# A change to a kernel

A Trainium2 kernel in Tile for eight cores. Each change is traced through the code before it is run; then its result is given, and at the end why.

## The inputs

From the reference program:

~~~python
kernel_name = 'mk_sandwich_d1_jaxref_r4_2a57c9'
_drawn_inputs = setup_float32
def setup_float32(seed: int=0):
    np.random.seed(seed)
    _w = jnp.asarray
    def _L0_attn_setup():
        import math
        import jax, jax.numpy as jnp
        import numpy as np
        NUM_HEAD = 16
        BLOCK_SIZE = 512
        def get_slopes(n):
            def pow2(n):
                start = 2 ** (-2 ** (-(math.log2(n) - 3)))
                return [start * start ** i for i in range(n)]
            if math.log2(n).is_integer():
                return pow2(n)
            c = 2 ** math.floor(math.log2(n))
            return pow2(c) + get_slopes(2 * c)[0::2][:n - c]
        key = jax.random.key(0)
        ks = jax.random.split(key, 5)
        B, T, C = (4, 512, 256)
        x = jax.random.normal(ks[0], (B, T, C), dtype=jnp.float32)
        Wq = 0.02 * jax.random.normal(ks[1], (C, C), dtype=jnp.float32)
        Wk = 0.02 * jax.random.normal(ks[2], (C, C), dtype=jnp.float32)
        Wv = 0.02 * jax.random.normal(ks[3], (C, C), dtype=jnp.float32)
        Wo = 0.02 * jax.random.normal(ks[4], (C, C), dtype=jnp.float32)
        return {'x': x, 'Wq': Wq, 'Wk': Wk, 'Wv': Wv, 'Wo': Wo}
    _L0_attn_in = _L0_attn_setup()
    def _L0_ffn_setup():
        import jax, jax.numpy as jnp
        import numpy as np
        B, S, H, I, E, TOP_K = (1, 512, 256, 512, 8, 2)
        key = jax.random.key(0)
        ks = jax.random.split(key, 6)
        x = jax.random.normal(ks[0], (B, S, H), dtype=jnp.float32)
        Wr = jax.random.normal(ks[1], (H, E), dtype=jnp.float32) * (1.0 / np.sqrt(H))
        br = jnp.zeros((E,), dtype=jnp.float32)
        W1 = jax.random.normal(ks[2], (E, H, I), dtype=jnp.float32) * (1.0 / np.sqrt(H))
        W3 = jax.random.normal(ks[3], (E, H, I), dtype=jnp.float32) * (1.0 / np.sqrt(H))
        W2 = jax.random.normal(ks[4], (E, I, H), dtype=jnp.float32) * (1.0 / np.sqrt(I))
        return {'x': x, 'Wr': Wr, 'br': br, 'W1': W1, 'W3': W3, 'W2': W2}
    _L0_ffn_in = _L0_ffn_setup()
    _d = {'L0_attn_x': _L0_attn_in['x'], 'L0_attn_Wq': _L0_attn_in['Wq'], 'L0_attn_Wk': _L0_attn_in['Wk'], 'L0_attn_Wv': _L0_attn_in['Wv'], 'L0_attn_Wo': _L0_attn_in['Wo'], 'L0_ffn_Wr': _L0_ffn_in['Wr'], 'L0_ffn_br': _L0_ffn_in['br'], 'L0_ffn_W1': _L0_ffn_in['W1'], 'L0_ffn_W3': _L0_ffn_in['W3'], 'L0_ffn_W2': _L0_ffn_in['W2']}
    _x0 = _d['L0_attn_x']
    _d['L0_attn_x'] = jax.random.normal(jax.random.fold_in(jax.random.key(0), 1), (1, 4096, 256), dtype=_x0.dtype)
    del _x0
    return _d
def setup_float32(seed=0):
    import zlib
    import numpy as np
    out = dict(_drawn_inputs(seed))
    spreads = {'L0_ffn_br': (0.0, 0.1)}
    factors = {}
    for name, (base, spread) in spreads.items():
        noise = np.random.default_rng([zlib.crc32(name.encode()), seed]).standard_normal(out[name].shape)
        drawn = base * np.exp(spread * noise) if base else spread * noise
        out[name] = jnp.asarray(drawn.astype(out[name].dtype))
    for name, factor in factors.items():
        out[name] = (out[name] * factor).astype(out[name].dtype)
    return out
def setup_inputs():
    return {k: jnp.asarray(v).astype(jnp.bfloat16) for k, v in setup_float32(0).items()}
~~~

## The kernel

This version passes the check below.

~~~python
import math
import ml_dtypes
import numpy as np
import concourse.bass as bass
from concourse import mybir
F32 = mybir.dt.float32
F16 = mybir.dt.float16
BF16 = mybir.dt.bfloat16
U32 = mybir.dt.uint32
ALU = mybir.AluOpType
ACTF = mybir.ActivationFunctionType
AX = mybir.AxisListType
NH, HD, T, C, E, I = 16, 16, 4096, 256, 8, 512
NQ = T // 8
SLOPES = [2.0 ** (-0.5 * (h + 1)) for h in range(NH)]
VS = 1.0 / 16.0
BMAX = 2.0
WIN = 2 * BMAX + 12.0
VG = 4 * 4 * (HD + 1)
VF = VG + 8
CF = C + 8
ORDER = (1, 0, 3, 2)
WAFTER = 6
BUDGET = 1
KR = 28
def input_shard_spec():
    return {}
def _pieces(v):
    out = []
    v = np.asarray(v, np.float64)
    for _ in range(3):
        p = v.astype(np.float32).astype(ml_dtypes.bfloat16)
        out.append(p)
        v = v - p.astype(np.float64)
    return out
def _tables():
    j = np.arange(T)
    jl = j % 64
    jh = j - jl
    kb = np.ones((12, T), ml_dtypes.bfloat16)
    for i in range(3):
        kb[3 + 2 * i] = jh
        kb[4 + 2 * i] = jl
    qb = np.zeros((4, 9, 4, NQ), ml_dtypes.bfloat16)
    t = np.arange(NQ)
    for g in range(4):
        for hq in range(4):
            s = SLOPES[4 * g + hq]
            for i, p in enumerate(_pieces(-s * 8 * t)):
                qb[hq, i, g] = p
            for i, p in enumerate(_pieces(s)):
                qb[hq, 3 + 2 * i, g] = p
                qb[hq, 4 + 2 * i, g] = p
    mask = np.zeros((8, 128, 128), ml_dtypes.bfloat16)
    sel = np.zeros((128, 16), ml_dtypes.bfloat16)
    p = np.arange(128)
    for hq in range(4):
        for u in range(16):
            sel[32 * hq + u, u] = 1
            for c in range(8):
                mask[c, 32 * hq + u] = np.where(p > 8 * u + c, -1e30, 0.0)
    cen = np.eye(C) - 1.0 / C
    blk = np.zeros((128, 32), ml_dtypes.bfloat16)
    for hq in range(4):
        blk[32 * hq : 32 * hq + 32, 8 * hq : 8 * hq + 8] = 1
    far = (np.arange(1024)[None, :] - 8 * p[:, None]).astype(np.float16)
    return kb, qb, mask, sel, cen.astype(ml_dtypes.bfloat16), blk, far
def _pieces_of(a, h, windowed):
    n = NQ
    if windowed:
        n = 16 + math.ceil(WIN / SLOPES[h] / 8)
    bins, cur, used = [], [], 0
    for kc in range(8 * a + 8):
        q0 = max(0, 16 * kc - 128 * a)
        q1 = min(128, 16 * kc + n - 128 * a)
        while q1 > q0:
            room = 512 - used
            if room == 0 or (kc >= 8 * a and q0 == 16 * kc - 128 * a and room < 16):
                bins.append((h, cur, used))
                cur, used = [], 0
                continue
            w = min(room, q1 - q0)
            cur.append((kc, q0, q0 + w, used))
            used += w
            q0 += w
    bins.append((h, cur, used))
    return bins
def _slots(a, windowed):
    slots, rest = [], {r: [] for r in range(4)}
    def pair(todo):
        used = []
        while True:
            left = sorted((r for r in todo if todo[r]), key=lambda r: (-len(todo[r]), r))
            if len(left) < 2:
                break
            fresh = [r for r in left if r not in used]
            two = fresh[:2] if len(fresh) >= 2 else left[:2]
            slots.append([todo[r].pop(0) for r in two])
            used = two if len(fresh) >= 2 and not used else []
    for g in (3, 2, 1, 0):
        todo = {r: [] for r in range(4)}
        for r in range(4):
            for h, cur, used in _pieces_of(a, 4 * g + r, windowed):
                (todo if used >= 480 else rest)[r].append(([(h, cur)], used))
        pair(todo)
        for r in range(4):
            rest[r] += todo[r]
    for r in range(4):
        banks = []
        for heads, used in sorted(rest[r], key=lambda b: -b[1]):
            k = next((k for k in range(len(banks)) if banks[k][1] + used <= 512), None)
            if k is None:
                banks.append((heads, used))
            else:
                more, off = banks[k]
                more = more + [(h, [(kc, q0, q1, o + off) for kc, q0, q1, o in cur]) for h, cur in heads]
                banks[k] = (more, off + used)
        rest[r] = banks
    pair(rest)
    slots += [[one] for r in range(4) for one in rest[r]]
    return slots
def _runs(starts):
    out, i = [], 0
    while i < len(starts):
        if i + 1 == len(starts):
            out.append((starts[i], 16, 1))
            break
        step, k = starts[i + 1] - starts[i], 2
        while i + k < len(starts) and starts[i + k] - starts[i + k - 1] == step:
            k += 1
        out.append((starts[i], step, k))
        i += k
    return out
def kernel(tc, ins, outs):
    nc = tc.nc
    x, wq, wk, wv, wo = (ins["L0_attn_" + n] for n in ("x", "Wq", "Wk", "Wv", "Wo"))
    wr, br, w1, w3, w2 = (ins["L0_ffn_" + n] for n in ("Wr", "br", "W1", "W3", "W2"))
    out = outs[0]
    groups = [list(range(8))]
    kb_np, qb_np, mask_np, sel_np, cen_np, blk_np, far_np = _tables()
    kb_d = nc.inline_tensor(kb_np, name="kbias")
    qb_d = nc.inline_tensor(qb_np, name="qbias")
    mask_d = nc.inline_tensor(mask_np, name="cmask")
    sel_d = nc.inline_tensor(sel_np, name="csel")
    cen_d = nc.inline_tensor(cen_np, name="ccen")
    blk_d = nc.inline_tensor(blk_np, name="cblk")
    far_d = nc.inline_tensor(far_np, name="cfar")
    idb_d = nc.inline_tensor(np.eye(128).astype(ml_dtypes.bfloat16), name="idb")
    id16_d = nc.inline_tensor(np.eye(128, dtype=np.float16), name="id16")
    id32_d = nc.inline_tensor(np.eye(128, dtype=np.float32), name="id32")
    iota_d = nc.inline_tensor(np.tile(np.arange(8, dtype=np.float32), (128, 1)), name="iota8")
    core_d = nc.inline_tensor(np.broadcast_to(np.arange(8, dtype=np.float32)[:, None, None], (8, 128, 1)).copy(), name="corec")
    pid = nc.sync.partition_id()
    from contextlib import ExitStack
    with ExitStack() as st:
        st.enter_context(tc.manual_schedule(engines={mybir.EngineType.PE, mybir.EngineType.Activation, mybir.EngineType.DVE}))
        cst = st.enter_context(tc.sbuf_pool(name="cst", bufs=1))
        wkp = st.enter_context(tc.sbuf_pool(name="wkp", bufs=3))
        pp = st.enter_context(tc.sbuf_pool(name="pp", bufs=6))
        early = ExitStack()
        stp = early.enter_context(tc.sbuf_pool(name="stp", bufs=1))
        sps = st.enter_context(tc.psum_pool(name="sps", bufs=2))
        ops = st.enter_context(tc.psum_pool(name="ops", bufs=1))
        gps = st.enter_context(tc.psum_pool(name="gps", bufs=2))
        def misc(shape, dt):
            return gps.tile(shape, dt, name="gu", tag="gu")
        xf = x[:, :, :].rearrange("o t d -> (o t) d")
        xk = stp.tile([128, 4, C], BF16, name="xk")
        xq = cst.tile([128, 4, C], BF16, name="xq")
        nc.sync.dma_start(
            out=xk[:], in_=xf.rearrange("(r i p) d -> r p i d", r=8, i=4)[bass.ds(pid, 1)].rearrange("o p i d -> (o p) i d")
        )
        wk_s = stp.tile([128, 2, C], BF16, name="wk_s")
        wv_s = stp.tile([128, 2, C], BF16, name="wv_s")
        wq_s = stp.tile([128, 2, C], BF16, name="wq_s")
        wo_s = cst.tile([128, 2, C], BF16, name="wo_s")
        cen = stp.tile([128, 2, C], BF16, name="cen")
        idb = cst.tile([128, 128], BF16, name="idbs")
        id16 = cst.tile([128, 128], F16, name="id16s")
        id32 = cst.tile([128, 128], F32, name="id32s")
        nc.scalar.dma_start(out=wk_s[:], in_=wk[:, :].rearrange("(k p) m -> p k m", p=128))
        nc.scalar.dma_start(out=cen[:], in_=cen_d[:, :].rearrange("(k p) m -> p k m", p=128))
        nc.scalar.dma_start(out=idb[:], in_=idb_d[:, :])
        nc.gpsimd.dma_start(out=wq_s[:], in_=wq[:, :].rearrange("(k p) m -> p k m", p=128))
        nc.gpsimd.dma_start(out=wv_s[:], in_=wv[:, :].rearrange("(k p) m -> p k m", p=128))
        nc.sync.dma_start(
            out=xq[:], in_=xf.rearrange("(a p r) d -> r p a d", a=4, p=128)[bass.ds(pid, 1)].rearrange("o p a d -> (o p) a d")
        )
        blk = stp.tile([128, 32], BF16, name="blk")
        warm = cst.tile([1, 8], F32, name="warm")
        nc.vector.memset(warm[:], 0.0)
        nc.scalar.activation(warm[:], warm[:], ACTF.Exp)
        kall = cst.tile([128, 4, T], BF16, name="kall")
        vall = cst.tile([128, 4, 8, VF], F16, name="vall")
        qb = stp.tile([128, 4, NQ], BF16, name="qb")
        mhalf = cst.tile([128, 8], F32, name="mhalf")
        nc.gpsimd.memset(mhalf[:], -0.5)
        nc.gpsimd.memset(qb[:], 0.0)
        for hq in range(4):
            nc.sync.dma_start(out=kall[32 * hq + 16 : 32 * hq + 28, 3, :], in_=kb_d[:, :])
        def key_bias(hq):
            nc.sync.dma_start(
                out=kall[32 * hq + 16 : 32 * hq + 28, 0:3, :], in_=kb_d[:, :].unsqueeze(1).to_broadcast([12, 3, T])
            )
        key_bias(0)
        key_bias(1)
        for hq in range(4):
            nc.sync.dma_start(out=qb[32 * hq + 16 : 32 * hq + 25, :, :], in_=qb_d[hq])
        key_bias(2)
        key_bias(3)
        sel = cst.tile([128, 16], BF16, name="sel")
        nc.sync.dma_start(out=sel[:], in_=sel_d[:, :])
        mask = cst.tile([128, 128], BF16, name="mask")
        nc.sync.dma_start(out=mask[:], in_=mask_d[bass.ds(pid, 1), :, :].rearrange("o p u -> (o p) u"))
        core = cst.tile([128, 1], F32, name="core")
        nc.sync.dma_start(out=core[:], in_=core_d[bass.ds(pid, 1), :, :].rearrange("o p u -> (o p) u"))
        nc.sync.dma_start(out=blk[:], in_=blk_d[:, :])
        nc.sync.dma_start(out=wo_s[:], in_=wo[:, :].rearrange("(k p) m -> p k m", p=128))
        nc.sync.dma_start(out=id32[:], in_=id32_d[:, :])
        nc.sync.dma_start(out=id16[:], in_=id16_d[:, :])
        iota8 = cst.tile([128, 8], F32, name="iota8s")
        nc.sync.dma_start(out=iota8[:], in_=iota_d[:, :])
        wr_s = cst.tile([128, 2, E], BF16, name="wr_s")
        nc.sync.dma_start(out=wr_s[:], in_=wr[:, :].rearrange("(k p) m -> p k m", p=128))
        br_s = cst.tile([128, E], BF16, name="br_s")
        nc.sync.dma_start(out=br_s[:], in_=br.rearrange("(o e) -> o e", o=1).to_broadcast([128, E]))
        w1_s = cst.tile([128, E, 2, I], BF16, name="w1_s")
        w3_s = cst.tile([128, E, 2, I], BF16, name="w3_s")
        w2_s = cst.tile([128, E, 4, C], BF16, name="w2_s")
        one16 = cst.tile([1, 512], F16, name="one16")
        ones1 = cst.tile([128, 1], F16, name="ones1")
        wkp_s = stp.tile([128, 2, NH, 32], F16, name="wkp_s")
        wqp_s = stp.tile([128, 2, NH, 32], F16, name="wqp_s")
        wvp_s = stp.tile([128, 2, C], F16, name="wvp_s")
        nc.vector.memset(wkp_s[:], 0.0)
        nc.vector.memset(wqp_s[:], 0.0)
        nc.vector.memset(one16[:], 0.0)
        nc.vector.memset(ones1[:], 1.0)
        vloc = stp.tile([128, 4, VF], F16, name="vloc")
        nc.gpsimd.memset(vloc[:], 1.0)
        vl4 = vloc[:, :, 0:VG].rearrange("p g (i h d) -> p g i h d", i=4, h=4)
        va = vall[:, :, :, 0:VG].rearrange("p g r (i h d) -> p g r i h d", i=4, h=4)
        def centred(w, dst, padded):
            ps = sps.tile([128, 2, 512], F32, name="sp", tag="sp")
            for mb in range(2):
                for k in range(2):
                    nc.tensor.matmul(ps[:, mb, 0:C], lhsT=cen[:, k, 128 * mb : 128 * mb + 128], rhs=w[:, k, :], start=k == 0, stop=k == 1)
            if padded:
                nc.scalar.mul(dst[:, :, :, 0:HD], ps[:, :, 0:C].rearrange("p k (h d) -> p k h d", h=NH), 16.0)
            else:
                nc.scalar.mul(dst[:], ps[:, :, 0:C], 16.0)
        def rstd(mv, eps, name, n=1):
            ve = wkp.tile([128, n], F32, name="ve", tag="ve")
            nc.vector.tensor_scalar_add(ve[:], mv[:, :, 1], eps)
            r = wkp.tile([128, n], F32, name="rs", tag="rs")
            nc.gpsimd.tensor_tensor(r[:], ve[:], mhalf[:, 0:n], ALU.pow)
            return r
        def turn(xt, name):
            xT = stp.tile([128, 2, NQ], BF16, name="xT" + name)
            for k in range(2):
                tp = misc([128, NQ], BF16)
                for i in range(4):
                    nc.tensor.transpose(tp[:, 128 * i : 128 * i + 128], xt[:, i, 128 * k : 128 * k + 128], idb[:])
                nc.scalar.copy(xT[:, k, :], tp[:])
            return xT
        def stats(xt, mv):
            s6 = wkp.tile([128, 4, 6], F32, name="s64", tag="s64")
            for i in range(4):
                nc.vector.bn_stats(s6[:, i, :], xt[:, i, :])
            for i in range(4):
                nc.vector.bn_aggr(mv[:, i, :], s6[:, i, :])
        def halves(r, name):
            hl = wkp.tile([128, 2, 4], BF16, name="hl" + name)
            nc.vector.tensor_copy(hl[:, 0, :], r[:])
            nc.vector.tensor_tensor(hl[:, 1, :], r[:], hl[:, 0, :], ALU.subtract)
            return hl
        def along(hl, rb):
            for i in range(4):
                for u in range(2):
                    nc.tensor.matmul(
                        rb[:, 128 * i : 128 * i + 128], lhsT=hl[:, u, i : i + 1].to_broadcast([128, 128]), rhs=idb[:],
                        start=u == 0, stop=u == 1,
                    )
        def proj_mm(w, xT, g, ps):
            for k in range(2):
                nc.tensor.matmul(ps, lhsT=w[:, k, 4 * g : 4 * g + 4, :], rhs=xT[:, k, :], start=k == 0, stop=k == 1)
        def scale(dst, ps, sc, rb):
            nc.vector.scalar_tensor_tensor(dst, ps, sc, rb[:], ALU.mult, ALU.mult)
        def norm2(sq, g, ps):
            nc.tensor.matmul(ps[32 * g : 32 * g + 32, :], lhsT=blk[:], rhs=sq[:], start=True, stop=True, tile_position=(0, 32 * g))
        kloc = stp.tile([128, 4, NQ], BF16, name="kloc")
        qraw = stp.tile([128, 4, NQ], BF16, name="qraw")
        qh = cst.tile([128, 4, NQ], BF16, name="qh")
        mvk = wkp.tile([128, 4, 2], F32, name="mvk")
        mvq = wkp.tile([128, 4, 2], F32, name="mvq")
        heat = misc([128, 512], F32)
        for _ in range(4):
            nc.tensor.matmul(
                heat[:], lhsT=wkp_s[:, 0, 0:4, :], rhs=wkp_s[:, 0].rearrange("p h r -> p (h r)"), start=True, stop=True
            )
        centred(wk_s, wkp_s, True)
        xkT = turn(xk, "k")
        stats(xk, mvk)
        rk = rstd(mvk, 1e-5, "k", 4)
        k3 = ops.tile([128, NQ], F32, name="k3ps", tag="o")
        proj_mm(wkp_s, xkT, 3, k3[:])
        centred(wq_s, wqp_s, True)
        k3s = stp.tile([128, NQ], F32, name="raw", tag="raw")
        nc.scalar.copy(k3s[:], k3[:])
        xqT = turn(xq, "q")
        stats(xq, mvq)
        ka = sps.tile([128, 2, 512], F32, name="sp", tag="sp")
        proj_mm(wkp_s, xkT, 2, ka[:, 0, :])
        hlk = halves(rk, "k")
        rv = wkp.tile([128, 4], F32, name="rv")
        nc.vector.tensor_scalar_mul(rv[:], rk[:], VS / 16)
        rbk = ops.tile([128, NQ], F32, name="rbk", tag="y")
        along(hlk, rbk)
        rq = rstd(mvq, 1e-5, "q", 4)
        scale(kloc[:, 3, :], k3s[:], 1 / 16, rbk)
        centred(wv_s, wvp_s, False)
        q3 = ops.tile([128, NQ], F32, name="q3ps", tag="o")
        proj_mm(wqp_s, xqT, 3, q3[:])
        hlq = halves(rq, "q")
        q3s = stp.tile([128, NQ], F32, name="raw", tag="raw")
        nc.scalar.copy(q3s[:], q3[:])
        rbq = misc([128, NQ], F32)
        along(hlq, rbq)
        rbks = stp.tile([128, NQ], F32, name="rbks")
        nc.scalar.copy(rbks[:], rbk[:])
        proj_mm(wkp_s, xkT, 1, ka[:, 1, :])
        scale(qraw[:, 3, :], q3s[:], 1 / 64, rbq)
        nc.vector.tensor_tensor(qh[:, 3, :], qraw[:, 3, :], qb[:, 3, :], ALU.add)
        scale(kloc[:, 2, :], ka[:, 0, :], 1 / 16, rbks)
        vps = []
        for i2 in range(2):
            if i2 == 0:
                ps = misc([128, 2, C], F32)[:]
            else:
                ps = sps.tile([128, 2, 512], F32, name="sp", tag="sp")[:, 0, :].rearrange("p (b c) -> p b c", b=2)
            for b in range(2):
                for k in range(2):
                    nc.tensor.matmul(
                        ps[:, b, :], lhsT=xkT[:, k, 128 * (2 * i2 + b) : 128 * (2 * i2 + b) + 128], rhs=wvp_s[:, k, :],
                        start=k == 0, stop=k == 1,
                    )
            vps.append(ps)
        rbqs = stp.tile([128, NQ], F32, name="rbqs")
        for i in range(4):
            src = vps[i // 2][:, i % 2, :].rearrange("p (g h d) -> p g h d", g=4, h=4)
            nc.scalar.mul(vl4[:, :, i, :, 0:HD], src, rv[:, i : i + 1])
        nc.scalar.copy(rbqs[:], rbq[:])
        k0 = ops.tile([128, NQ], F32, name="k0ps", tag="o")
        proj_mm(wkp_s, xkT, 0, k0[:])
        q2 = ops.tile([128, NQ], F32, name="q2ps", tag="y")
        proj_mm(wqp_s, xqT, 2, q2[:])
        q1 = misc([128, NQ], F32)
        proj_mm(wqp_s, xqT, 1, q1[:])
        q0 = misc([128, NQ], F32)
        proj_mm(wqp_s, xqT, 0, q0[:])
        scale(kloc[:, 1, :], ka[:, 1, :], 1 / 16, rbks)
        scale(kloc[:, 0, :], k0[:], 1 / 16, rbks)
        for g, ps in ((2, q2), (1, q1), (0, q0)):
            scale(qraw[:, g, :], ps[:], 1 / 64, rbqs)
            nc.vector.tensor_tensor(qh[:, g, :], qraw[:, g, :], qb[:, g, :], ALU.add)
        def largest(src, eng, ps):
            sqs = []
            for g in (3, 2, 1, 0):
                sq = stp.tile([128, NQ], BF16, name="sq", tag="sq", bufs=4)
                eng.tensor_tensor(sq[:], src[:, g, :], src[:, g, :], ALU.mult)
                sqs.append((g, sq))
            for g, sq in sqs:
                yield None
                norm2(sq, g, ps)
            mx = wkp.tile([128, 1], F32, name="n2mx")
            nc.vector.reduce_max(mx[:], ps[:], axis=AX.X)
            yield mx
        def key_norms():
            for kmx in largest(kloc, nc.vector, ops.tile([128, NQ], F32, name="nk", tag="y")):
                yield
            nc.vector.tensor_scalar_min(vloc[:, 0, VG : VG + 1], kmx[:], 60000.0)
        steps = [(a, slot) for a in ORDER for slot in _slots(a, True)]
        sc, ex = {}, {}
        def open_o():
            o_ps = ops.tile([128, 4, 128], F32, name="o_ps", tag="o")
            hold["o"] += 1
            nc.tensor.matmul(o_ps[:].rearrange("p g q -> p (g q)"), lhsT=one16[0:1, 0:128], rhs=one16[:], start=True, stop=False, skip_group_check=True)
            return o_ps
        def scores(a, slots):
            outs, work, late = [], [], []
            for i, slot in enumerate(slots):
                s_ps = sps.tile([128, 2, 512], F32, name="sp", tag="sp")
                mine = []
                for b, (heads, used) in enumerate(slot):
                    for h, cur in heads:
                        for kc, q0, q1, off in cur:
                            mine.append((sum(w[1] == b for w in mine), b, 32 * (h % 4), h // 4, kc, q0, q1, off))
                        runs = _runs([off for kc, q0, _, off in cur if q0 == 16 * kc - 128 * a])
                        late += [(sum(w[2] == b and w[1] == i for w in late), i, b, 32 * (h % 4), run) for run in runs]
                outs.append((s_ps, mine))
                work += [(w[0], i, w[1], w[2:], s_ps) for w in mine]
            for n, i, b, (r, g, kc, q0, q1, off), s_ps in sorted(work, key=lambda w: w[:3]):
                nc.tensor.matmul(
                    s_ps[:, b, off : off + q1 - q0],
                    lhsT=kall[r : r + KR, g, 128 * kc : 128 * kc + 128],
                    rhs=qh[r : r + KR, g, 128 * a + q0 : 128 * a + q1],
                    start=n == 0, stop=False, skip_group_check=True,
                )
            for n, i, b, r, (s0, step, cnt) in sorted(late, key=lambda w: w[:3]):
                v = outs[i][0][:, b, s0 : s0 + 16]
                m = sel[r : r + 32, :]
                if cnt > 1:
                    v = bass.AP(v.tensor, v.offset, [list(v.ap[0]), [step, cnt], [1, 16]])
                    m = m.unsqueeze(1).to_broadcast([32, cnt, 16])
                nc.tensor.matmul(v, lhsT=mask[r : r + 32, :], rhs=m, start=False, stop=False, skip_group_check=True)
            return outs
        def expo(slot, s_ps):
            p_sb = pp.tile([128, 2, 512], F16, name="p_sb", tag="p")
            useds = [used for _, used in slot]
            lo = min(useds)
            first = nc.scalar.activation(p_sb[:, 0 : len(slot), 0:lo], s_ps[:, 0 : len(slot), 0:lo], ACTF.Exp)
            for b, u in enumerate(useds):
                if u > lo:
                    nc.scalar.activation(p_sb[:, b, lo:u], s_ps[:, b, lo:u], ACTF.Exp)
            return p_sb, first
        def weigh(o_ps, todo):
            jobs = sorted(((w[0], i, w[1], w, p_sb) for i, (work, p_sb) in enumerate(todo) for w in work), key=lambda j: j[:3])
            jobs = [j[3:] for j in jobs]
            for (n, b, r, g, kc, q0, q1, off), p_sb in jobs:
                nc.tensor.matmul(
                    o_ps[r : r + HD + 1, g, q0:q1],
                    lhsT=va[:, g, kc // 4, kc % 4, r // 32, :],
                    rhs=p_sb[:, b, off : off + q1 - q0],
                    start=False, stop=False, skip_group_check=True, tile_position=(0, r),
                )
        flag = cst.tile([128, 1], F32, name="flag")
        def check_bound():
            for qmx in largest(qraw, nc.gpsimd, misc([128, NQ], F32)):
                yield
            kmx = wkp.tile([128, 1], F32, name="kmxa")
            nc.vector.reduce_max(kmx[:], vall[:, 0, :, VG : VG + 1].rearrange("p r o -> p (r o)"), axis=AX.X)
            nc.vector.tensor_tensor(qmx[:], qmx[:], kmx[:], ALU.mult)
            over = wkp.tile([128, 1], F16, name="over")
            nc.vector.tensor_scalar(over[:], qmx[:], BMAX * BMAX * 0.97, None, ALU.is_gt)
            for _ in range(3):
                yield
            fl = misc([128, 1], F32)
            nc.tensor.matmul(fl[:], lhsT=over[:].to_broadcast([128, 128]), rhs=ones1[:], start=True, stop=True)
            nc.vector.tensor_copy(flag[:], fl[:])
            early.close()
            late = st.enter_context(tc.sbuf_pool(name="late", bufs=1))
            hold["first"] = late.tile([128, 8, CF], BF16, name="first")
            hold["gath"] = late.tile([128, 3, 8, C], BF16, name="gath")
        def load_experts(after):
            for e in range(E):
                for d, w, k in ((w1_s, w1, "(k p) i -> p k i"), (w3_s, w3, "(k p) i -> p k i"), (w2_s, w2, "(k p) i -> p k i")):
                    one = nc.sync.dma_start(out=d[:, e], in_=w[e, :, :].rearrange(k, p=128))
                    tc.add_manual_dep(
                        one.ins, after.ins.name,
                        mybir.DependencyInfo(mybir.DependencyClass.Sync, mybir.DependencyReason.DATA),
                        reason="the expert weights follow the keys and values",
                    )
        x1s, x2ts, cws = {}, {}, {}
        hold = {"o": 0, "tail": False}
        def row_max(a):
            far = wkp.tile([128, 1024], F16, name="far", bufs=1)
            nc.sync.dma_start(out=far[:], in_=far_d[:, :])
            farm = wkp.tile([128, 1024], BF16, name="farm", bufs=1)
            nc.vector.tensor_scalar(farm[:], far[:], core[:], -1e30, ALU.is_gt, ALU.mult)
            m = wkp.tile([128, NH], F32, name="rmx")
            for h in range(NH):
                r, g = 32 * (h % 4), h // 4
                mj = wkp.tile([128, 8], F32, name="mj")
                for j in range(a + 1):
                    ps = sps.tile([128, 2, 512], F32, name="sp", tag="sp")
                    for b in range(2):
                        k0 = 1024 * j + 512 * b
                        nc.tensor.matmul(
                            ps[:, b, :], lhsT=qh[r : r + KR, g, 128 * a : 128 * a + 128], rhs=kall[r : r + KR, g, k0 : k0 + 512],
                            start=True, stop=True,
                        )
                    for b in range(2):
                        pf = ps[:, b, :]
                        if j == a:
                            sm = wkp.tile([128, 512], F32, name="smk", bufs=1)
                            nc.vector.tensor_tensor(sm[:], pf, farm[:, 512 * b : 512 * b + 512], ALU.add)
                            pf = sm[:]
                        nc.vector.reduce_max(mj[:, 2 * j + b : 2 * j + b + 1], pf, axis=AX.X)
                nc.vector.reduce_max(m[:, h : h + 1], mj[:, 0 : 2 * a + 2], axis=AX.X)
            mp = wkp.tile([128, NH, 32], BF16, name="mp")
            nc.vector.memset(mp[:], 0.0)
            nc.vector.tensor_scalar_mul(m[:], m[:], -1.0)
            for i in range(3):
                nc.vector.tensor_copy(mp[:, :, 25 + i], m[:])
                if i < 2:
                    nc.vector.tensor_tensor(m[:], m[:], mp[:, :, 25 + i], ALU.subtract)
            tp = misc([128, 4, 128], BF16)
            for g in range(4):
                nc.tensor.transpose(tp[:, g, :], mp[:, 4 * g : 4 * g + 4, :].rearrange("p h r -> p (h r)"), idb[:])
            nc.vector.tensor_tensor(qh[:, :, 128 * a : 128 * a + 128], qh[:, :, 128 * a : 128 * a + 128], tp[:], ALU.add)
        def post(a, o_ps):
            o_sb = wkp.tile([128, 4, 128], F32, name="o_sb", bufs=2)
            nc.vector.tensor_copy(o_sb[:], o_ps[:])
            yield
            yield
            hold["o"] -= 1
            t_ps = misc([128, 4, 128], F32)
            for g in range(4):
                nc.tensor.transpose(t_ps[:, g, :], o_sb[:, g, :], id32[:])
            tv = t_ps[:].rearrange("p g (h r) -> p (g h) r", h=4)
            rl = wkp.tile([128, NH, 1], F32, name="rl")
            nc.vector.reciprocal(rl[:], tv[:, :, HD : HD + 1])
            on = wkp.tile([128, NH, HD], F16, name="on")
            nc.vector.tensor_tensor(on[:], tv[:, :, 0:HD], rl[:].to_broadcast([128, NH, HD]), ALU.mult)
            for _ in range(2):
                yield
            t2 = misc([128, 2, 128], F16)
            onf = on[:].rearrange("p h d -> p (h d)")
            for k in range(2):
                nc.tensor.transpose(t2[:, k, :], onf[:, 128 * k : 128 * k + 128], id16[:])
            onT = wkp.tile([128, 2, 128], F16, name="onT")
            nc.vector.tensor_copy(onT[:], t2[:])
            yield
            a_ps = misc([128, C], F32)
            for k in range(2):
                nc.tensor.matmul(a_ps[:], lhsT=onT[:, k, :], rhs=wo_s[:, k, :], start=k == 0, stop=k == 1)
            at = wkp.tile([128, C], F32, name="at", bufs=1)
            nc.scalar.copy(at[:], a_ps[:])
            s6 = wkp.tile([128, 6], F32, name="s6", tag="s6")
            nc.vector.bn_stats(s6[:], at[:])
            mv = wkp.tile([128, 1, 2], F32, name="mvp")
            nc.vector.bn_aggr(mv[:, 0, :], s6[:])
            r = rstd(mv, 1e-5 * VS * VS, "a")
            yield
            yield
            x1 = wkp.tile([128, C], F32, name="x1", bufs=4)
            nc.vector.tensor_scalar(x1[:], at[:], mv[:, 0, 0:1], r[:], ALU.subtract, ALU.mult)
            nc.vector.tensor_tensor(x1[:], x1[:], xq[:, a, :], ALU.add)
            x1s[a] = x1
            yield
            s6 = wkp.tile([128, 6], F32, name="s6", tag="s6")
            nc.vector.bn_stats(s6[:], x1[:])
            mv = wkp.tile([128, 1, 2], F32, name="mvp")
            nc.vector.bn_aggr(mv[:, 0, :], s6[:])
            r = rstd(mv, 1e-5, "b")
            yield
            yield
            xh = wkp.tile([128, C], F16, name="xh2", bufs=2)
            if a == ORDER[-1]:
                nb = wkp.tile([128, 1], F32, name="nb")
                nc.vector.tensor_scalar(nb[:], r[:], mv[:, 0, 0:1], -1.0, ALU.mult, ALU.mult)
                nc.scalar.activation(xh[:], x1[:], ACTF.Identity, bias=nb[:], scale=r[:])
            else:
                nc.vector.tensor_scalar(xh[:], x1[:], mv[:, 0, 0:1], r[:], ALU.subtract, ALU.mult)
            yield
            t3 = misc([128, 2, 128], F16)
            for k in range(2):
                nc.tensor.transpose(t3[:, k, :], xh[:, 128 * k : 128 * k + 128], id16[:])
            x2t = wkp.tile([128, 2, 128], F16, name="x2t")
            nc.vector.tensor_copy(x2t[:], t3[:])
            x2ts[a] = x2t
            ready.extend((a, e, half) for e in range(E) for half in range(2))
            yield
            l_ps = misc([128, E], F32)
            for k in range(2):
                nc.tensor.matmul(l_ps[:], lhsT=x2t[:, k, :], rhs=wr_s[:, k, :], start=k == 0, stop=k == 1)
            lg = wkp.tile([128, E], F32, name="lg")
            nc.vector.tensor_tensor(lg[:], l_ps[:], br_s[:], ALU.add)
            mx = wkp.tile([128, 8], F32, name="mx")
            ix = wkp.tile([128, 8], U32, name="ix")
            nc.vector.max(mx[:], lg[:])
            nc.vector.max_index(ix[:], mx[:], lg[:])
            ixf = wkp.tile([128, 2], F32, name="ixf")
            nc.vector.tensor_copy(ixf[:], ix[:, 0:2])
            th = wkp.tile([128, 1], F32, name="th")
            df = wkp.tile([128, 1], F32, name="df")
            nc.vector.tensor_tensor(df[:], mx[:, 0:1], mx[:, 1:2], ALU.subtract)
            yield
            nc.scalar.activation(th[:], df[:], ACTF.Tanh, scale=0.5)
            yield
            wgt = wkp.tile([128, 2], F32, name="wgt")
            nc.vector.tensor_scalar(wgt[:, 0:1], th[:], 0.5, 0.5, ALU.mult, ALU.add)
            nc.vector.tensor_scalar(wgt[:, 1:2], th[:], -0.5, 0.5, ALU.mult, ALU.add)
            c1 = wkp.tile([128, E], F32, name="c1")
            nc.vector.tensor_scalar(c1[:], iota8[:], ixf[:, 0:1], wgt[:, 0:1], ALU.is_equal, ALU.mult)
            c2 = wkp.tile([128, E], F32, name="c2")
            nc.vector.tensor_scalar(c2[:], iota8[:], ixf[:, 1:2], wgt[:, 1:2], ALU.is_equal, ALU.mult)
            cw = wkp.tile([128, E], F32, name="cw")
            nc.vector.tensor_tensor(cw[:], c1[:], c2[:], ALU.add)
            cws[a] = cw
        pipe = {"h": None, "y": []}
        ys, accs = {}, {}
        def gate_up(a, e, half, wide):
            gu = (sps.tile([128, 2, 2, 128], F32, name="sp", tag="sp") if wide else misc([128, 2, 2, 128], F32))
            src = x2ts[a]
            for v, w in ((0, w1_s), (1, w3_s)):
                for j in range(2):
                    ic = 2 * half + j
                    for k in range(2):
                        nc.tensor.matmul(gu[:, v, j, :], lhsT=w[:, e, k, 128 * ic : 128 * ic + 128], rhs=src[:, k, :], start=k == 0, stop=k == 1)
            return gu
        def gating(gu, late):
            th = wkp.tile([128, 2, 128], F32, name="tht")
            hh = wkp.tile([128, 2, 128], BF16, name="hht", bufs=4)
            if late:
                nc.scalar.activation(th[:], gu[:, 0], ACTF.Silu)
                nc.vector.scalar_tensor_tensor(hh[:], th[:], 2.0, gu[:, 1], ALU.mult, ALU.mult)
                return hh
            nc.scalar.activation(th[:], gu[:, 0], ACTF.Tanh, scale=0.5)
            gg = wkp.tile([128, 2, 128], F32, name="ggt")
            nc.vector.scalar_tensor_tensor(gg[:], th[:], 1.0, gu[:, 0], ALU.add, ALU.mult)
            nc.vector.tensor_tensor(hh[:], gg[:], gu[:, 1], ALU.mult)
            return hh
        def second(a, e, half, hh, late):
            if half == 0:
                ys[a] = ops.tile([128, C], F32, name="y_ps", tag="o" if late and not hold["o"] and e % 2 else "y")
            for j in range(2):
                ic = 2 * half + j
                nc.tensor.matmul(ys[a][:], lhsT=hh[:, j, :], rhs=w2_s[:, e, ic, :], start=ic == 0, stop=ic == 3)
            if half == 0:
                return
            while a not in cws:
                beside(1)
            c = cws[a][:, e : e + 1]
            if e == 0:
                accs[a] = wkp.tile([128, C], F32, name="acc", bufs=2)
                nc.scalar.mul(accs[a][:], ys[a][:], c)
            elif late and not posts:
                nc.vector.scalar_tensor_tensor(accs[a][:], ys[a][:], c, accs[a][:], ALU.mult, ALU.add)
            else:
                yc = wkp.tile([128, C], F32, name="yc", bufs=2)
                nc.scalar.mul(yc[:], ys[a][:], c)
                nc.gpsimd.tensor_tensor(accs[a][:], accs[a][:], yc[:], ALU.add)
            if e == E - 1:
                dones.append(done(a, accs[a]))
        def unit(u, wide=False, late=False):
            gate(late)
            if len(pipe["y"]) > (2 if u is not None else 0):
                one, hh = pipe["y"].pop(0)
                second(*one, hh, late)
            pipe["h"] = (u, gate_up(*u, wide)) if u is not None else None
        def gate(late=False):
            h, pipe["h"] = pipe["h"], None
            if h is not None:
                pipe["y"].append((h[0], gating(h[1], late)))
        def drain(late=False):
            while pipe["h"] is not None or pipe["y"]:
                unit(None, late=late)
            while dones:
                background()
        def done(a, yt):
            s6 = wkp.tile([128, 6], F32, name="s6", tag="s6")
            nc.vector.bn_stats(s6[:], yt[:])
            mv = wkp.tile([128, 1, 2], F32, name="mvp")
            nc.vector.bn_aggr(mv[:, 0, :], s6[:])
            r = rstd(mv, 4e-5, "c")
            nc.vector.tensor_scalar_sub(yt[:], yt[:], mv[:, 0, 0:1])
            yield
            yield
            ob = wkp.tile([128, CF], BF16, name="ob")
            nc.vector.scalar_tensor_tensor(ob[:, 0:C], yt[:], r[:], x1s[a][:], ALU.mult, ALU.add)
            if a == ORDER[0]:
                nc.vector.tensor_copy(ob[:, C:CF], flag[:].to_broadcast([128, CF - C]))
            obs[a] = ob
        dones = []
        def background():
            for gen in list(dones):
                if next(gen, "end") == "end":
                    dones.remove(gen)
        obs = {}
        def send(a):
            n = CF if a == ORDER[0] else C
            to = hold["first" if a == ORDER[0] else "gath"]
            to = to[:] if a == ORDER[0] else to[:, ORDER.index(a) - 1]
            with tc.collective(replica_groups=groups, shared_outs=[to], sems=1) as cc:
                (rs,) = cc.sems
                inc = cc.remote_dma_broadcast_einops(to, obs[a][:, 0:n], remote_sem=rs, repeat="R p f -> S p R f")
                cc.wait_inc(rs, inc, acquire=[to])
            nc.sync.dma_start(out=out[:, :, :].rearrange("o (a p r) d -> a p (o r) d", a=4, p=128)[a], in_=to[:, :, 0:C])
        order = ORDER
        last = {a: max(n for n, st_ in enumerate(steps) if st_[0] == a) for a in order}
        ready, posts, sent = [], [], []
        o_of, pend = {}, []
        def beside(count):
            for _ in range(count):
                for one in list(posts):
                    for _ in range(2 if one[0] == ORDER[0] and one[0] not in x2ts else 1):
                        if next(one[1], "end") == "end":
                            posts.remove(one)
                if not (posts and hold["tail"]):
                    background()
            for d in list(obs):
                if d not in sent and not posts:
                    send(d)
                    sent.append(d)
        def fill(n):
            if ready and n >= 0:
                unit(ready.pop(0))
        def exp_of(n):
            if n < len(steps) and n not in ex:
                ex[n] = expo(steps[n][1], sc[n][0])
        def score(ns):
            ns = [n for n in ns if n < len(steps) and n not in sc]
            tiles = sorted({steps[n][0] for n in ns}, key=order.index)
            for a in tiles:
                mine = [n for n in ns if steps[n][0] == a]
                for n, o in zip(mine, scores(a, [steps[n][1] for n in mine])):
                    sc[n] = o
        def turn_of(n):
            a = steps[n][0]
            two = bool(ready) and n + 1 <= last[a]
            took = [n, n + 1] if two else [n]
            for m in took:
                exp_of(m)
            gate()
            score([took[-1] + 1, took[-1] + 2] if two else [n + 1, n + 2])
            if not two:
                exp_of(n + 1)
            if n == WAFTER:
                load_experts(ex[n][1])
            if a not in o_of:
                o_of[a] = open_o()
            pend.extend((sc[m][1], ex[m][0]) for m in took)
            if len(pend) >= 2 or took[-1] == last[a]:
                weigh(o_of[a], pend)
                pend.clear()
            if took[-1] == last[a]:
                posts.append((a, post(a, o_of[a])))
            for m in took:
                if n >= 4:
                    beside(1)
                if two:
                    exp_of(m + 2)
                    gate()
                fill(m)
            return took[-1] + 1
        kslots = kall[:].rearrange("p g (r t) -> p g r t", r=8)
        kparts = {(g, hq): kslots[32 * hq : 32 * hq + 16, g] for g in range(4) for hq in range(4)}
        with tc.collective(
            replica_groups=groups, shared_outs=[*kparts.values(), *(vall[:, g] for g in range(4))], sems=8
        ) as cc:
            tot = {}
            def send_k(g):
                tot[g] = 0
                for hq in range(4):
                    tot[g] += cc.remote_dma_broadcast_einops(
                        kparts[g, hq], kloc[32 * hq : 32 * hq + 16, g], remote_sem=cc.sems[g], repeat="R p t -> S p R t"
                    )
            def send_v(g):
                tot[4 + g] = cc.remote_dma_broadcast_einops(
                    vall[:, g], vloc[:, g], remote_sem=cc.sems[4 + g], repeat="R p f -> S p R f"
                )
            def wait_k(g):
                cc.wait_inc(cc.sems[g], tot[g], acquire=[kparts[g, hq] for hq in range(4)])
            def wait_v(g):
                cc.wait_inc(cc.sems[4 + g], tot[4 + g], acquire=[vall[:, g]])
            send_k(3)
            send_k(2)
            send_v(3)
            wait_k(3)
            for n in (0, 1):
                sc[n] = scores(steps[n][0], [steps[n][1]])[0]
            ex[0] = expo(steps[0][1], sc[0][0])
            send_k(1)
            send_v(2)
            wait_k(2)
            wait_v(3)
            send_k(0)
            send_v(1)
            norms = key_norms()
            n = 0
            while n < 5:
                n = turn_of(n)
                next(norms, None)
            for _ in norms:
                pass
            wait_v(2)
            send_v(0)
            for g in (1, 0):
                wait_k(g)
                wait_v(g)
        dones.append(check_bound())
        while n < len(steps):
            n = turn_of(n)
        hold["tail"] = True
        wide = False
        while posts or ready:
            late = True
            beside(1)
            for _ in range(1):
                if ready:
                    wide = not wide
                    unit(ready.pop(0), wide, late)
        drain(True)
        for d in obs:
            if d not in sent:
                send(d)
        anyf = wkp.tile([1, 1], F32, name="anyf")
        nc.vector.reduce_max(anyf[:], hold["first"][0:1, :, C], axis=AX.X)
        anyi = cst.tile([1, 1], mybir.dt.int32, name="anyi")
        nc.vector.tensor_copy(anyi[:], anyf[:])
        redo = nc.values_load(anyi[0:1, 0:1], min_val=0, max_val=128)
        with tc.If(redo > 0):
            cws.clear()
            for a in range(4):
                row_max(a)
                o_ps = open_o()
                for slot in _slots(a, False):
                    s_ps, work = scores(a, [slot])[0]
                    weigh(o_ps, [(work, expo(slot, s_ps)[0])])
                for _ in post(a, o_ps):
                    pass
                ready.clear()
                for e in range(E):
                    for half in range(2):
                        unit((a, e, half))
                drain()
                send(a)
~~~

## The check

Each version is built for the chip and then run in the instruction-level simulator with its race detector on. The run must end, and the outputs must be finite and agree with the reference within bounds. A version can fail by a data race, a semaphore race, a deadlock, NaN or inf, wrong values, a read of memory that it has not written, or a refusal by the build. The simulator fills memory that was never written with NaN and refuses most reads of bytes that still belong to an earlier tile. Tile gives a tile its slot at its first write; tiles of one tag take their slots in the order in which the code first writes them, while other ready work may be reordered; a deadlock over slots is found when the kernel is built. The race detector takes semaphore waits and drains, with what follows from them, as order. Queue order serves between TensorE's matmuls and transposes, except in the row-tile case below; on another engine it does not order a compute instruction's write after an earlier compute instruction's read, whatever the distance. It also counts as data races, when nothing orders them, two engines on one PSUM bank and 32-partition quadrant, reads included; two matmuls from different row tiles of one tiling mode into one bank and quadrant; and two Pool instructions in which different Q7 cores both read or both write the same 16 partitions, the cores being counted from each operand's start partition. A wait on an engine's compute instruction covers its earlier compute instructions. Most reads of SBUF or PSUM bytes last written under another tensor's name are refused, padding included.

## Change 1, to the kernel above

~~~diff
--- before.py
+++ after.py
@@ -19,8 +19,9 @@
 VG = 4 * 4 * (HD + 1)
 VF = VG + 8
 CF = C + 8
-ORDER = (1, 0, 3, 2)
+ORDER = (0, 1, 3, 2)
 WAFTER = 6
+LEAD = 3
 BUDGET = 1
 KR = 28
 def input_shard_spec():
@@ -376,13 +377,14 @@
             nc.vector.reduce_max(mx[:], ps[:], axis=AX.X)
             yield mx
         def key_norms():
-            for kmx in largest(kloc, nc.vector, ops.tile([128, NQ], F32, name="nk", tag="y")):
+            for kmx in largest(kloc, nc.vector, ops.tile([128, NQ], F32, name="nk", tag="o")):
                 yield
             nc.vector.tensor_scalar_min(vloc[:, 0, VG : VG + 1], kmx[:], 60000.0)
-        steps = [(a, slot) for a in ORDER for slot in _slots(a, True)]
+        steps = [[(a, slot) for slot in _slots(a, True)] for a in ORDER]
+        steps = steps[0][:4] + steps[1][:LEAD] + steps[0][4:] + steps[1][LEAD:] + steps[2] + steps[3]
         sc, ex = {}, {}
-        def open_o():
-            o_ps = ops.tile([128, 4, 128], F32, name="o_ps", tag="o")
+        def open_o(tag="o"):
+            o_ps = ops.tile([128, 4, 128], F32, name="o_ps", tag=tag)
             hold["o"] += 1
             nc.tensor.matmul(o_ps[:].rearrange("p g q -> p (g q)"), lhsT=one16[0:1, 0:128], rhs=one16[:], start=True, stop=False, skip_group_check=True)
             return o_ps
@@ -680,7 +682,7 @@
         order = ORDER
         last = {a: max(n for n, st_ in enumerate(steps) if st_[0] == a) for a in order}
         ready, posts, sent = [], [], []
-        o_of, pend = {}, []
+        o_of, pend = {}, {}
         def beside(count):
             for _ in range(count):
                 for one in list(posts):
@@ -719,11 +721,10 @@
             if n == WAFTER:
                 load_experts(ex[n][1])
             if a not in o_of:
-                o_of[a] = open_o()
-            pend.extend((sc[m][1], ex[m][0]) for m in took)
-            if len(pend) >= 2 or took[-1] == last[a]:
-                weigh(o_of[a], pend)
-                pend.clear()
+                o_of[a] = open_o("y" if a == ORDER[0] else "o")
+            pend.setdefault(a, []).extend((sc[m][1], ex[m][0]) for m in took)
+            if len(pend[a]) >= 2 or took[-1] == last[a]:
+                weigh(o_of[a], pend.pop(a))
             if took[-1] == last[a]:
                 posts.append((a, post(a, o_of[a])))
             for m in took:
@@ -772,9 +773,10 @@
             while n < 5:
                 n = turn_of(n)
                 next(norms, None)
+                if n == 3:
+                    wait_v(2)
             for _ in norms:
                 pass
-            wait_v(2)
             send_v(0)
             for g in (1, 0):
                 wait_k(g)
~~~

### Trace

1. The diff in order.
 - `ORDER = (0, 1, 3, 2)`: query tile 0 is now first and tile 1 second. It touches the step list, `send`, and the slots of `first` and `gath`.
 - `LEAD = 3`: a constant for the step list.
 - `key_norms`: the PSUM tile `nk` moves from tag "y" to tag "o" of pool `ops`.
 - `steps`: four slots of the first tile, three of the second, then the rest of the first, the rest of the second, and the other two tiles.
 - `open_o(tag="o")`: the tag becomes a parameter.
 - `pend` becomes a dict keyed by tile; `weigh` pops per tile.
 - `turn_of`: the accumulator of `ORDER[0]` opens on "y", every other one on "o".
 - `wait_v(2)` moves into the `n < 5` loop, after the turn that returns 3.

2. ORDER and the output indices. `hold["first"]` is used for `a == ORDER[0]`, and `gath[:, ORDER.index(a) - 1]` gives 0, 1 and 2 for tiles 1, 3 and 2. The flag column is copied into `ob` for `ORDER[0]`, which `send` transmits with n = CF. All of these follow the name `ORDER`, so the indices stay within bounds.

3. The step list needs the slot count of tile 0. In `_pieces_of(0, h, True)`, n = 16 + ceil(2·2^((h+1)/2)).
 - For h = 12 to 15, n is at least 128, so each head has the triangle 128 + 112 + ... + 16 = 576 columns: a bin of about 512 and a remainder.
 - h = 11 has n = 144 and also 576. h = 10 has n = 107: 107 + 107 + 96 + 80 + 64 + 48 + 32 + 16 = 550. h = 9 has n = 80 and 480 columns.
 - h = 8 has n = 62 and 406 columns. Heads 0 to 7 lie between 149 and 336.
 In `_slots`, group 3 contributes four full bins, one per r, hence two pairs. Group 2 contributes r = 1, 2 and 3 with one full bin each, hence one pair, and one bin goes to `rest`. The remainders pack into about eight banks, hence four or so further slots. Tile 0 therefore has about 7 slots, certainly more than 4. So `steps[0][:4]` holds four tile 0 slots, and steps 4, 5 and 6 belong to tile 1.

4. `pend`. Turn 0 leaves one entry under tile 0, and turn 1 makes two and weighs them. Turns 2 and 3 do likewise. Turn 4 puts one entry under tile 1, not weighed until turn 5. Score tiles come from tag "sp" with two buffers, and `expo` copies each to `p_sb` (6 buffers), so a pending entry holds only a `p_sb`. At the interleave back to tile 0, one tile 1 entry may stay pending over the remaining tile 0 steps, holding one of the six. That closes without a cycle.

5. `wait_v(2)`. It is now issued once the turn that ran n = 2 returns 3. `send_v(2)` was issued before the loop, so `tot[6]` exists. Does a `weigh` read `vall[:, 2]` before it? Turn 1 weighs slots 0 and 1, which are the group 3 pairs (g = 3), acquired by `wait_v(3)`. Turn 3 weighs slots 2 and 3, where g = 2 first appears, after the new wait. Slot 3 comes from `rest` pairs and may hold heads of any group, with 16-column pieces of h < 8. The bins there are paired by the longest list of banks: r = 3 first, whose first bank is the 512 bin of h = 11 (g = 2), then r = 0, whose first bank is 406 (h = 8) plus 64 (h = 12). Both are groups 2 and 3, so slot 3 is covered.
 `score` at turn 2 already issues step 4, which is tile 1's first slot. That is a group 3 pair if its full bins are numerous, which they are, since tile 1 runs over 16 key chunks against tile 0's 8. The keys needed are g = 3 and 2, both acquired.

6. PSUM tags in `ops`, one buffer each. Before the loop, `k0` is the last tile on "o" and `q2` the last on "y"; both are read by DVE `scale` instructions issued earlier. Turn 0 opens tile 0's accumulator on "y", freed by `q2`. It is read by the `o_sb` copy in `post(0)`, after its last slot. The later `y_ps` tiles on "y" come only after `ready` fills, which is after that copy. That side closes.

7. Tag "o" is now shared by `nk` and tile 1's accumulator. Does `nk` finish before `open_o("o")` is emitted? `key_norms` runs by `next(norms, None)` once after each turn, and `largest` yields `None` before every `norm2`, then yields `mx` after `reduce_max`.
 - After turn 0: `ops.tile(... tag="o")` is called, the squares are issued, and the generator stops before `norm2` of g = 3.
 - After turn 1: `norm2` g = 3, the first write of `nk`, which takes the "o" slot.
 - After turn 2: `norm2` g = 2. After turn 3: g = 1.
 - After turn 4: `norm2` g = 0 and then `nc.vector.reduce_max(mx[:], ps[:], axis=AX.X)`, the last read of `nk`.
 `ready` is empty, so `two` is false and n advances by one each time.

8. Turn 4 itself. `a = steps[4][0]` is 1, and `a not in o_of` holds, so `open_o("o")` issues `nc.tensor.matmul(o_ps[:]..., lhsT=one16[0:1, 0:128], ...)` inside the turn, before the fifth `next`. This matmul is the first write of a second "o" tile. The pool has one buffer, held by `nk` since the call after turn 1. Release of `nk` depends on all its accessors: `norm2` for g = 0 on TensorE and the DVE `reduce_max`, both emitted after this matmul.

9. Can TensorE run the last `norm2` first? `tc.manual_schedule(engines={PE, Activation, DVE})` keeps PE in the written order, and the Trainium skill says that matmuls start and complete in program order. So the opening matmul waits for the release of `nk`, the release waits for `reduce_max`, that waits for `norm2` of g = 0, and that stands behind the opening matmul on the same engine. The cycle is closed, on every schedule. In the version before, `nk` lived on "y" and the only accumulator opened in those turns lived on "o", so no such pair existed.

10. Remaining places, briefly. From turn 4 on, `beside(1)` has no post to advance until tile 0 ends. `check_bound` uses the misc tag and is unaffected. The redo branch calls `open_o()` on "o" as before.

11. Weighing. Steps 2, 4, 5 and 6 found no fault. Steps 7 to 9 give a slot cycle on tag "o" that does not depend on timing and is met while the kernel is built, ahead of any run-time race or value. The forecast is a deadlock over the slot.

Verdict before the run: it deadlocks (chance of passing: 4 in 100).

### Result

The version deadlocked.

~~~text
concourse.bass_interp.DeadlockException: Deadlock detected!
Tile o_ps_573 (needed by I-574, InstMatmult from kernel.py::389) is waiting for a slot of tag 'o' of pool 'ops' (bufs=1); all of that tag's slots are held by nk_442.
Tile sq_656 (needed by I-657, InstTensorTensor from kernel.py::371) is waiting for a slot of tag 'sq' (without tag= or offset=, a tile's tag is its name) of pool 'stp' (bufs=4); all of that tag's slots are held by sq_449, sq_650, sq_652, sq_654.
If the tiles on a line above must be live at the same time, raise bufs= for their tag or give some of them another tag.
Core 0, ins I-575, InstMatmult from kernel.py::291 deadlocked waiting for instruction I-574, InstMatmult from kernel.py::389 to start in instruction I-575
Core 0, ins I-577, InstTensorReduce from kernel.py::377 deadlocked waiting for instruction I-575, InstMatmult from kernel.py::291 to complete in instruction I-577
Core 0, ins I-578, InstTensorScalarPtr from kernel.py::382 deadlocked waiting for instruction I-577, InstTensorReduce from kernel.py::377 to complete in instruction I-578
Core 0, ins I-579, InstRemoteDMABroadcastHostgenTriggerAnt from kernel.py::751 deadlocked waiting for instruction I-578, InstTensorScalarPtr from kernel.py::382 to complete in instruction I-579
Core 0, ins I-580, InstRemoteWaitInc from kernel.py::755 deadlocked waiting for instruction I-579, InstRemoteDMABroadcastHostgenTriggerAnt from kernel.py::751 to start in instruction I-580
Core 0, ins I-581, InstRemoteWaitInc from kernel.py::757 deadlocked waiting for instruction I-580, InstRemoteWaitInc from kernel.py::755 to start in instruction I-581
Core 0, ins I-582, InstRemoteWaitInc from kernel.py::755 deadlocked waiting for instruction I-581, InstRemoteWaitInc from kernel.py::757 to start in instruction I-582
Core 0, ins I-583, InstRemoteWaitInc from kernel.py::757 deadlocked waiting for instruction I-579, InstRemoteDMABroadcastHostgenTriggerAnt from kernel.py::751 to complete in instruction I-583
[cut]
~~~

## Trying a fix

Steps 7 to 9 found this: I-574, line 389, opens o_ps_573 while nk_442 holds the only "o" slot; I-575, line 291, is the norm2 behind it and I-577, line 377, the maximum. sq_656 is downstream. `nk` needs a slot that no accumulator uses; `misc` has one.

~~~diff
--- before.py
+++ after.py
@@ -378,5 +378,5 @@
             yield mx
         def key_norms():
-            for kmx in largest(kloc, nc.vector, ops.tile([128, NQ], F32, name="nk", tag="o")):
+            for kmx in largest(kloc, nc.vector, misc([128, NQ], F32)):
                 yield
             nc.vector.tensor_scalar_min(vloc[:, 0, VG : VG + 1], kmx[:], 60000.0)
~~~

Tag "gu" has two buffers, last held by `q1` and `q0`, whose `scale` reads are written before the loop, and nothing else takes one until `check_bound`. PSUM keeps eight banks. Tile 0 counts seven slots, the first four from groups 3 and 2, and tile 1's first three from group 3, so the waits suffice. The risk is a fault hidden later, where two accumulators, `check_bound` and the first post overlap. Chance of passing: 84 in 100.

The patched version passed the check.

The patch cures the fault: `nk` shares no tag with an accumulator, so neither opening matmul waits for the key norms. The run confirms that nothing else blocks the build and that the later overlap of accumulators, `check_bound` and post stays correct; the patched version was not run on a chip. The step order, the early `wait_v(2)` and both accumulator tags are kept. `nk` holds one "gu" buffer, idle in those turns.

## Why change 1 failed

Tile releases a tile's slot only after all of its accessors, so on a one-buffer tag the next tile's first write must not stand, on an in-order engine, ahead of an access that the release needs. The single buffer is in the code, and the message names the holder. Before the change, `nk` had tag "y", and the turns in which its norms ran opened one accumulator, on "o".

On a chip. The build stops while the instructions are being ordered, so no program exists and nothing reaches a chip.

The trace in hindsight. The forecast was right, by the true cause; steps 7 to 9 decided it. Recounted, tile 0 has 8 rest banks and 7 slots, so step 4 of the list does open tile 1.

Step 10 is false: "`check_bound` uses the misc tag and is unaffected". It also takes four `sq` buffers through `largest`, and the message shows `sq_656` waiting on that tag, likely its fourth square behind the stuck key square. That is downstream of the cycle. In the patched version the last key square is read by the `norm2` written after turn 4, before `check_bound` starts, and no opening matmul ahead of it waits for `nk`.

Step 5's "if its full bins are numerous" was left uncounted: tile 1 has three full bins for each of heads 13 to 15 and two for head 12, hence five group 3 pairs, more than the three that `LEAD` takes. Step 9 took the effect of `tc.manual_schedule` as given; the message settles it, since I-575 waits for I-574 to start.

To carry over. When a change moves a tile to another tag of a one-buffer pool and interleaves work, list the turn of that tile's last access and of the next first write on the tag; if an in-order engine meets the write before an access that the release of the tile needs, directly or through other instructions, the build deadlocks.
